# A change to a kernel

A Trainium2 kernel in Tile for eight cores. Each change is traced through the code before it is run; then its result is given, and at the end why.

## The inputs

From the reference program:

~~~python
kernel_name = 'mk_cond_seq_d2_seqx_r8_a4cafb'
~~~

The reference program's inputs, by name, type and shape, before any split over the cores:

~~~text
x: bfloat16 [16, 128, 128]
cond_1024: bfloat16 [16, 128]
L0_cond_W_ada: bfloat16 [128, 768]
L0_cond_b_ada: bfloat16 [768]
L0_cond_Wq: bfloat16 [128, 128]
L0_cond_bq: bfloat16 [128]
L0_cond_Wk: bfloat16 [128, 128]
L0_cond_bk: bfloat16 [128]
L0_cond_Wv: bfloat16 [128, 128]
L0_cond_bv: bfloat16 [128]
L0_cond_Wo: bfloat16 [128, 128]
L0_cond_bo: bfloat16 [128]
L0_cond_W1: bfloat16 [128, 512]
L0_cond_b1: bfloat16 [512]
L0_cond_W2: bfloat16 [512, 128]
L0_cond_b2: bfloat16 [128]
L1_cond_W_ada: bfloat16 [128, 128]
L1_cond_b_ada: bfloat16 [128]
L1_cond_ln1_g: bfloat16 [128]
L1_cond_ln1_b: bfloat16 [128]
L1_cond_Wqkv: bfloat16 [3072, 128]
L1_cond_qn_g: bfloat16 [64]
L1_cond_qn_b: bfloat16 [64]
L1_cond_kn_g: bfloat16 [64]
L1_cond_kn_b: bfloat16 [64]
L1_cond_Wout: bfloat16 [128, 1024]
L1_cond_mlp_g: bfloat16 [128]
L1_cond_mlp_b: bfloat16 [128]
L1_cond_Wgate: bfloat16 [8, 128]
L1_cond_fc1s: bfloat16 [8, 512, 128]
L1_cond_b1s: bfloat16 [8, 512]
L1_cond_fc2s: bfloat16 [8, 128, 512]
L1_cond_b2s: bfloat16 [8, 128]
~~~

## The kernel

This version passes the check below.

~~~python
import math
import numpy as np
import concourse.bass as bass
from concourse import mybir
dt = mybir.dt
F32, F32R, BF, F16 = dt.float32, dt.float32r, dt.bfloat16, dt.float16
AF = mybir.ActivationFunctionType
OP = mybir.AluOpType
AX = mybir.AxisListType
EPS = 1e-5
NPASS = 6
NT = 32
def input_shard_spec():
    m = ("core_a", "core_b", "hbm")
    return {"x": (m, None, None), "cond_1024": (m, None)}
CB = []
STEP = []
def consts():
    import ml_dtypes
    p = np.arange(128)
    idm = np.eye(128, dtype=np.float32)
    blk = (p[:, None] // 64 == p[None, :] // 64).astype(np.float32) / 64
    ns0 = np.zeros((128, 4), np.float32)
    ns1 = np.zeros((128, 8), np.float32)
    for c in range(4):
        ns0[32 * np.arange(4) + 24 + c, c] = -1
    for c in range(8):
        ns1[64 * np.arange(2) + c, c] = -1
    e0 = (p[:, None] == 0).astype(np.float32)
    b2 = (p[:, None] // 64 == np.arange(2)[None, :]).astype(np.float32) / 64
    parts = [idm, idm - blk, np.ones((128, 128), np.float32), ns0, ns1, e0, b2]
    CB.clear()
    o = 0
    for q in parts:
        CB.append((o, o + q.shape[1]))
        o += q.shape[1]
    parts.append(np.zeros((128, o % 2), np.float32))
    f = np.stack([-((p % 32 >= 16) & (p % 32 < 24)).astype(np.float32), -((p % 32 >= 8) & (p % 32 < 16)).astype(np.float32), p + 1.0, 0 * p], 1)
    return np.concatenate(parts, 1).astype(ml_dtypes.bfloat16), f.astype(np.float32)
def selconst():
    import ml_dtypes
    s = np.zeros((32, 16, 128), np.float32)
    for c in range(16):
        for t in range(2):
            s[2 * c + t, c, 64 * t:64 * t + 64] = 1
    return s.astype(ml_dtypes.bfloat16)
def rowconst():
    w, out = 1.0 + 1e-6, []
    for k in range(NPASS):
        s = np.float32(w / (NT + 1))
        STEP.append(float(s))
        out.append((np.arange(NT) + 1).astype(np.float32) * s)
        w = float(s) * (1 + 1e-5)
    return np.broadcast_to(np.concatenate(out)[None, :], (128, NT * NPASS)).astype(np.float32).copy()
def bc(ap, dim, n):
    a = ap.unsqueeze(dim)
    shape = list(a.shape)
    shape[dim] = n
    return a.broadcast_to(shape)
def kernel(tc, ins, outs):
    nc = tc.nc
    V, S, G, T = nc.vector, nc.scalar, nc.gpsimd, nc.tensor
    L0 = lambda k: ins["L0_cond_" + k]
    L1 = lambda k: ins["L1_cond_" + k]
    RG = [list(range(8))]
    with tc.sbuf_pool(name="c", bufs=1) as cp, tc.sbuf_pool(name="w", bufs=2) as wp, tc.psum_pool(name="ps", bufs=1) as pp:
        def sb(shape, dtype, name):
            return cp.tile(shape, dtype, name=name)
        wz = sb([128, 512], BF, "wz")
        V.memset(wz[:].bitcast(dt.uint32), 0)
        def ps(b, dtype=F32):
            return pp.tile([128, 512 if dtype == F32 else 1024], dtype, name="ps%d" % b, tag="ps%d" % b, bufs=3 if b < 2 else 2)
        def row(h):
            return h[:].unsqueeze(0)
        def mm(out, lhsT, rhs, st, sp):
            T.matmul(out, lhsT, rhs, start=st, stop=sp)
        x = sb([128, 2, 128], BF, "x")
        nc.sync.dma_start(out=x[:], in_=ins["x"].rearrange("b n d -> n b d"))
        wada = sb([128, 768], BF, "wada")
        rowsA = sb([8, 128], BF, "rowsA")
        nc.scalar.dma_start(out=rowsA[0:2, :], in_=ins["cond_1024"][:, :])
        nc.scalar.dma_start(out=wada[:], in_=L0("W_ada")[:, :])
        nc.scalar.dma_start(out=rowsA[2:8, :], in_=L0("b_ada")[:].rearrange("(r d) -> r d", d=128))
        S.preload_act_table_set("natural_log_exp_and_others")
        ci, cf = consts()
        cbt = sb([128, ci.shape[1]], BF, "cbt")
        nc.sync.dma_start(out=cbt[:], in_=nc.inline_tensor(ci, name="constb")[:, :])
        cft = sb([128, cf.shape[1]], F32, "cft")
        wqkvo = sb([128, 4, 128], BF, "wqkvo")
        for i, k in enumerate(("Wq", "Wk", "Wv", "Wo")):
            nc.sync.dma_start(out=wqkvo[:, i, :], in_=L0(k)[:, :])
            if i == 1:
                nc.sync.dma_start(out=cft[:], in_=nc.inline_tensor(cf, name="constf")[:, :])
        epsc = sb([128, 1], F32, "epsc")
        G.memset(epsc[:], EPS)
        mhalf = sb([128, 1], F32, "mhalf")
        G.memset(mhalf[:], -0.5)
        brow = sb([128, 1280], BF, "brow")
        G.memset(brow[:].bitcast(dt.uint32), 0)
        off = {}
        o = 0
        for k, h, n in (("bq", L0("bq"), 128), ("bv", L0("bv"), 128), ("b_ada", L0("b_ada"), 768), ("bo", L0("bo"), 128), ("b2", L0("b2"), 128)):
            off[k] = o
            G.dma_start(out=brow[0:1, o:o + n], in_=row(h))
            o += n
        w1 = sb([128, 512], BF, "w1")
        nc.sync.dma_start(out=w1[:], in_=L0("W1")[:, :])
        w2 = sb([128, 4, 128], BF, "w2")
        nc.sync.dma_start(out=w2[:], in_=L0("W2").rearrange("(c p) d -> p c d", p=128))
        wpad = sb([128, 2, 16, 32], BF, "wpad")
        G.memset(wpad[:].rearrange("p a h e -> p (a h e)").bitcast(dt.uint32), 0)
        bqpad = sb([128, 16, 32], BF, "bqpad")
        G.memset(bqpad[:].rearrange("p h e -> p (h e)").bitcast(dt.uint32), 0)
        rowsB = sb([128, 128], BF, "rowsB")
        G.memset(rowsB[:].bitcast(dt.uint32), 0)
        cB = {}
        r = 0
        cB["b1"] = r
        G.dma_start(out=rowsB[r:r + 4, :], in_=L0("b1")[:].rearrange("(r d) -> r d", d=128))
        r += 4
        wqkv = sb([128, 16, 128], BF, "wqkv")
        for g in range(2):
            nc.sync.dma_start(out=wqkv[:, 8 * g:8 * g + 8, :], in_=L1("Wqkv")[1024 * g:1024 * g + 1024, :].rearrange("(c p) d -> p c d", p=128))
        for k, h in (("lb_ada", L1("b_ada")), ("ln1_g", L1("ln1_g")), ("ln1_b", L1("ln1_b")), ("mlp_g", L1("mlp_g")), ("mlp_b", L1("mlp_b"))):
            cB[k] = r
            nc.sync.dma_start(out=rowsB[r:r + 1, :], in_=row(h))
            r += 1
        for k in ("qn_b", "kn_g"):
            cB[k] = r
            nc.sync.dma_start(out=rowsB[r:r + 1, :].rearrange("r (t d) -> r t d", t=2), in_=bc(row(L1(k)), 1, 2))
            r += 1
        cB["wg"] = r
        nc.sync.dma_start(out=rowsB[r:r + 8, :], in_=L1("Wgate")[:, :])
        r += 8
        cB["b1s"] = r
        nc.sync.dma_start(out=rowsB[r:r + 32, :], in_=L1("b1s").rearrange("e (c d) -> (e c) d", d=128))
        r += 32
        grow = sb([128, 2, 64], BF, "grow")
        V.memset(grow[:].rearrange("p a d -> p (a d)").bitcast(dt.uint32), 0)
        nc.sync.dma_start(out=grow[0:1, 0, :], in_=row(L1("qn_g")))
        nc.sync.dma_start(out=grow[0:1, 1, :], in_=row(L1("kn_g")))
        sel = sb([128, 16, 128], BF, "sel")
        G.memset(sel[:].rearrange("p c d -> p (c d)").bitcast(dt.uint32), 0)
        nc.sync.dma_start(out=sel[0:32, :, :], in_=nc.inline_tensor(selconst(), name="constsel")[:, :, :])
        STEP.clear()
        rows = sb([128, NPASS, NT], F32, "rows")
        nc.sync.dma_start(out=rows[:].rearrange("p k t -> p (k t)"), in_=nc.inline_tensor(rowconst(), name="constrow")[:, :])
        wada1 = sb([128, 128], BF, "wada1")
        nc.sync.dma_start(out=wada1[:], in_=L1("W_ada")[:, :])
        browS = sb([128, 1024], BF, "browS")
        wvT = sb([128, 1, 1024], BF, "wvT")
        nc.sync.dma_start_transpose(out=wvT[:], in_=L1("Wqkv")[2048:3072, :])
        wout = sb([128, 8, 128], BF, "wout")
        nc.sync.dma_start(out=wout[:], in_=L1("Wout").rearrange("d (c p) -> d c p", p=128))
        woT = sb([128, 8, 128], BF, "woT")
        nc.sync.dma_start_transpose(out=woT[:], in_=L1("Wout")[:, :])
        fc1T = sb([128, 1, 4096], BF, "fc1T")
        nc.sync.dma_start_transpose(out=fc1T[:], in_=L1("fc1s").rearrange("e h d -> (e h) d"))
        fc2T = sb([128, 4, 1024], BF, "fc2T")
        nc.sync.dma_start_transpose(out=fc2T[:], in_=L1("fc2s").rearrange("e d h -> (e d) h"))
        idb, cen, onesb, nsel0, nsel1, e0c, blk2 = (cbt[:, o0:o1] for o0, o1 in CB)
        mq, mkk, t128 = (cft[:, i:i + 1] for i in range(3))
        id32 = sb([128, 128], F32, "id32")
        V.tensor_copy(id32[:], idb)
        id16 = sb([128, 128], F16, "id16")
        V.tensor_copy(id16[:], idb)
        e0b = e0c.broadcast_to([128, 128])
        def ln_stats(src, pool=False):
            st = wp.tile([128, 6], F32, name="st")
            ag = wp.tile([128, 2], F32, name="ag")
            rs = wp.tile([128, 1], F32, name="rs")
            V.bn_stats(st[:], src)
            V.bn_aggr(ag[:], st[:])
            if pool:
                G.tensor_scalar(rs[:], ag[:, 1:2], EPS, None, OP.add)
                G.tensor_tensor(rs[:], rs[:], mhalf[:], OP.pow)
            else:
                S.activation(rs[:], ag[:, 1:2], AF.Ln, bias=epsc[:])
                S.activation(rs[:], rs[:], AF.Exp, scale=-0.5)
            return ag, rs
        def ln_apply(src, dst, s):
            V.tensor_scalar(dst, src, s[0][:, 0:1], s[1][:], OP.subtract, OP.mult)
        def mod_hilo(b, src, scale, shift, name, act):
            p = ps(b)
            T.transpose(p[:, 0:128], src, id32[:])
            h32 = wp.tile([128, 128], F32, name="h32")
            hi = sb([128, 128], F16, name + "hi%d" % b)
            lo = sb([128, 128], F16, name + "lo%d" % b)
            if act:
                S.activation(h32[:], p[:, 0:128], AF.Identity, bias=shift, scale=scale)
            else:
                V.tensor_scalar(h32[:], p[:, 0:128], scale, shift, OP.mult, OP.add)
            V.tensor_copy(hi[:], h32[:])
            V.tensor_tensor(lo[:], h32[:], hi[:], OP.subtract)
            return hi, lo
        ET = mybir.EngineType
        man = tc.manual_schedule(engines={ET.PE, ET.Activation, ET.DVE, ET.Pool})
        man.__enter__()
        def adv(gen, label):
            while next(gen) != label:
                pass
        def warm(n, b=2):
            p = ps(b)
            for i in range(n):
                mm(p[:], wz[:, 0:128], wz[:], True, True)
        warm(7)
        pA = ps(2, BF)
        T.transpose(pA[:, 0:8], rowsA[:], idb[0:8, 0:8])
        colA = sb([128, 8], F32, "colA")
        cT = sb([128, 2], BF, "cT")
        ln0 = [sb([128, 128], F32, "ln0%d" % b) for b in range(2)]
        ln_apply(x[:, 0, :], ln0[0][:], ln_stats(x[:, 0, :]))
        V.tensor_copy(colA[:], pA[:, 0:8])
        V.tensor_copy(cT[:], colA[:, 0:2])
        ln_apply(x[:, 1, :], ln0[1][:], ln_stats(x[:, 1, :]))
        warm(2)
        pada = ps(2)
        for i, ch in enumerate((0, 1, 3, 4)):
            mm(pada[:, 2 * i:2 * i + 2], wada[:, ch * 128:(ch + 1) * 128], cT[:], True, True)
        ada = sb([128, 4, 2], F32, "ada")
        for i, ch in enumerate((0, 1, 3, 4)):
            V.tensor_scalar(ada[:, i, :], pada[:, 2 * i:2 * i + 2], colA[:, 2 + ch:3 + ch], float(i % 2), OP.add, OP.add)
        th = sb([128, 2], F32, "th")
        S.activation(th[:], colA[:, 0:2], AF.Exp, scale=-1.0)
        for i in range(2):
            V.tensor_copy(wpad[:, i, :, 0:24].rearrange("p h (r e) -> p h r e", r=3),
                          bc(wqkvo[:, i, :].rearrange("p (h e) -> p h e", h=16), 2, 3))
        vhi, vlo = sb([128, 2, 16, 9], F16, "vhi"), sb([128, 2, 16, 9], F16, "vlo")
        G.memset(vhi[:], 1.0)
        G.memset(vlo[:], 0.0)
        mx0 = sb([128, 2, 128], BF, "mx0")
        G.memset(mx0[:].rearrange("p b n -> p (b n)").bitcast(dt.uint32), 0)
        selq = sb([128, 8, 128], F16, "selq")
        rTs = [sb([128, 128], F16, "rT%d" % b) for b in range(2)]
        mx1 = sb([128, 2, 128], BF, "mx1")
        sc0 = 1.0 / math.sqrt(8.0)
        x1 = sb([128, 2, 128], F32, "x1")
        x1b = sb([128, 2, 128], F32, "x1b")
        xb = sb([128, 2, 128], F32, "xb")
        wog = sb([128, 2, 128], F32, "wog")
        gate = sb([128, 2, 2, 128], F32, "gate")
        w2g = sb([128, 2, 4, 128], F32, "w2g")
        gb2 = sb([128, 2, 128], F32, "gb2")
        bob2 = sb([128, 2, 128], F32, "bob2")
        def gates():
            pg = ps(2)
            for gi, ch in enumerate((2, 5)):
                for b in range(2):
                    dst = pg[:, (gi * 2 + b) * 128:(gi * 2 + b + 1) * 128]
                    mm(dst, cT[:, b:b + 1].broadcast_to([128, 128]), wada[:, ch * 128:(ch + 1) * 128], True, False)
                    mm(dst, e0b, brow[:, off["b_ada"] + ch * 128:off["b_ada"] + (ch + 1) * 128], False, True)
            pb = ps(2)
            mm(pb[:, 0:256], e0b, brow[:, off["bo"]:off["bo"] + 256], True, True)
            S.copy(gate[:].rearrange("p a b d -> p (a b d)"), pg[:])
            S.copy(bob2[:].rearrange("p a d -> p (a d)"), pb[:, 0:256])
            for b in range(2):
                G.tensor_tensor(wog[:, b, :], wqkvo[:, 3, :], gate[:, 0, b, :], OP.mult)
                G.tensor_tensor(xb[:, b, :], bob2[:, 0, :], gate[:, 0, b, :], OP.mult)
                G.tensor_tensor(xb[:, b, :], xb[:, b, :], x[:, b, :], OP.add)
            for b in range(2):
                G.tensor_tensor(gb2[:, b, :], bob2[:, 1, :], gate[:, 1, b, :], OP.mult)
            for b in range(2):
                G.tensor_tensor(w2g[:, b, :, :], w2[:], bc(gate[:, 1, b, :], 1, 4), OP.mult)
        def attn0(b):
            hi, lo = mod_hilo(b, ln0[b][:], ada[:, 1, b:b + 1], ada[:, 0, b:b + 1], "h0", b == 1)
            yield "h"
            qk = []
            for i, mcol in ((0, mq), (1, mkk)):
                dst = sb([128, 4, 128], F16, "qk%d%d" % (i, b))
                t1 = sb([128, 4, 128], F16, "qkt%d%d" % (i, b))
                p = ps(b)
                for c in range(4):
                    w = wpad[:, i, 4 * c:4 * c + 4, :].rearrange("p h e -> p (h e)")
                    d = p[:, c * 128:(c + 1) * 128]
                    mm(d, w, hi[:], True, False)
                    mm(d, w, lo[:], False, i == 1)
                    if i == 0:
                        mm(d, bqpad[:, 4 * c:4 * c + 4, :].rearrange("p h e -> p (h e)"), e0b, False, True)
                t1v = t1[:].rearrange("p c n -> p (c n)")
                S.copy(t1v, p[:])
                yield "qk"[i] + "p"
                V.scalar_tensor_tensor(dst[:].rearrange("p c n -> p (c n)"), t1v, mcol, p[:], OP.mult, OP.add)
                qk.append(dst)
                yield "qk"[i]
            Qp, Kp = qk
            p = ps(2)
            mm(p[:, 0:128], hi[:], wqkvo[:, 2, :], True, False)
            mm(p[:, 0:128], lo[:], wqkvo[:, 2, :], False, False)
            mm(p[:, 0:128], e0b, brow[:, off["bv"]:off["bv"] + 128], False, True)
            yield "vm"
            pv = p[:, 0:128].rearrange("p (h e) -> p h e", h=16)
            S.copy(vhi[:, b, :, 0:8], pv)
            yield "vh"
            V.tensor_tensor(vlo[:, b, :, 0:8], pv, vhi[:, b, :, 0:8], OP.subtract)
            yield "v"
            PT = sb([128, 4, 4, 128], F16, "PT0%d" % b)
            rsl = [slice(32 * j, 32 * j + 32) for j in range(4)]
            sp = [ps(b), ps(b), ps(b), ps(2)]
            for c in range(4):
                for j in range(4):
                    mm(sp[j][:, c * 128:(c + 1) * 128], Qp[rsl[j], c, :], Kp[rsl[j], c, :], True, True)
            yield "s"
            for j in range(4):
                V.tensor_reduce(mx0[:, b, 32 * j + 24:32 * j + 28], sp[j][:].rearrange("p (c k) -> p c k", c=4), AX.X, OP.max)
                yield "m%d" % j
            pm = ps(b, BF)
            T.transpose(pm[:, 0:128], mx0[:, b, :], idb)
            mT = wp.tile([128, 128], BF, name="mT")
            if b == 0:
                S.copy(mT[:], pm[:, 0:128])
            else:
                V.tensor_copy(mT[:], pm[:, 0:128])
            yield "mT"
            sp = [ps(b), ps(b), ps(b), ps(2)]
            for _ in range(3 - 2 * b):
                mm(sp[0][:], wz[:, 0:128], wz[:], True, True)
            for c in range(4):
                for j in range(4):
                    mm(sp[j][:, c * 128:(c + 1) * 128], Kp[rsl[j], c, :], Qp[rsl[j], c, :], True, False)
                for j in range(4):
                    mm(sp[j][:, c * 128:(c + 1) * 128], nsel0[rsl[j], c:c + 1].broadcast_to([32, 128]), mT[rsl[j], :], False, True)
            yield "st"
            for j in range(4):
                S.activation(PT[:, j, :, :].rearrange("p c q -> p (c q)"), sp[j][:], AF.Exp, scale=sc0)
                yield "e%d" % j
            p = ps(b)
            for j in range(4):
                for c in range(4):
                    h = 4 * c + j
                    mm(p[:, h * 9:(h + 1) * 9], PT[:, j, c, :], vhi[:, b, h, :], True, False)
                    mm(p[:, h * 9:(h + 1) * 9], PT[:, j, c, :], vlo[:, b, h, :], False, True)
            pv = p[:, 0:144].rearrange("p (h e) -> p h e", h=16)
            rc = wp.tile([128, 16], F32, name="rc")
            V.reciprocal(rc[:], pv[:, :, 8])
            O0 = wp.tile([128, 128], F32, name="O0")
            V.tensor_tensor(O0[:].rearrange("p (h e) -> p h e", h=16), pv[:, :, 0:8], bc(rc[:], 2, 8), OP.mult)
            yield "o"
            p = ps(b)
            T.transpose(p[:, 0:128], O0[:], id32[:])
            OT0 = wp.tile([128, 128], F32, name="OT0")
            S.copy(OT0[:], p[:, 0:128])
            yield "t"
            p = ps(b)
            mm(p[:, 0:128], OT0[:], wog[:, b, :], True, True)
            V.tensor_tensor(x1[:, b, :], p[:, 0:128], xb[:, b, :], OP.add)
            yield "x"
        wT = sb([128, 16, 128], F16, "wT")
        def copy(eng, dst, src):
            (S.copy if eng is S else eng.tensor_copy)(dst, src)
        def prep_w_mm(g, b):
            p = ps(b)
            for i in range(4):
                mm(p[:, i * 128:(i + 1) * 128], wqkv[:, 4 * g + i, :], cen, True, True)
            return p
        def prep_w_ev(g, p):
            V.tensor_copy(wT[:, 4 * g:4 * g + 4, :].rearrange("p c n -> p (c n)"), p[:])
        a0, a1 = attn0(0), attn0(1)
        adv(a0, "h")
        warm(1)
        adv(a1, "h")
        warm(3)
        gates()
        G.memset(mx1[:].rearrange("p b n -> p (b n)").bitcast(dt.uint32), 0)
        G.memset(selq[:].rearrange("p c d -> p (c d)").bitcast(dt.uint32), 0)
        for r_ in rTs:
            G.memset(r_[:].bitcast(dt.uint32), 0)
        G.memset(browS[:].bitcast(dt.uint32), 0)
        nc.sync.dma_start(out=browS[0:1, :], in_=L1("b2s")[:, :].rearrange("e d -> (e d)").unsqueeze(0))
        warm(1)
        V.tensor_copy(bqpad[0:1, :, 0:24].rearrange("p h (r e) -> p h r e", r=3),
                      bc(brow[0:1, off["bq"]:off["bq"] + 128].rearrange("p (h e) -> p h e", h=16), 2, 3))
        adv(a0, "qp")
        adv(a0, "q")
        adv(a0, "k")
        adv(a0, "vh")
        adv(a1, "qp")
        adv(a0, "v")
        adv(a1, "q")
        adv(a0, "s")
        adv(a1, "kp")
        adv(a0, "m0")
        adv(a0, "m1")
        adv(a1, "k")
        adv(a1, "vh")
        warm(4, 1)
        adv(a0, "m2")
        adv(a1, "v")
        adv(a0, "m3")
        adv(a1, "s")
        adv(a0, "mT")
        adv(a0, "st")
        for j in range(4):
            adv(a0, "e%d" % j)
        pw0 = prep_w_mm(0, 0)
        for j in range(4):
            adv(a1, "m%d" % j)
        adv(a1, "mT")
        pB = ps(0)
        mm(pB[:, 0:128], rowsB[:], idb, True, True)
        mm(pB[:, 128:256], wada1[:], idb, True, True)
        mm(pB[:, 256:384], e0b, grow[:].rearrange("p a d -> p (a d)"), True, True)
        adv(a1, "st")
        prep_w_ev(0, pw0)
        gk = sb([32, 2, 64], F32, "gk")
        V.tensor_copy(gk[:].rearrange("p a d -> p (a d)"), pB[0:32, 256:384])
        gq = sb([32, 64], F32, "gq")
        V.scalar_tensor_tensor(gq[:], gk[:, 0, :], 0.125, gk[:, 1, :], OP.mult, OP.mult)
        G.tensor_tensor(selq[0:32, :, :].rearrange("p c (t d) -> p (c t) d", t=2), sel[0:32, 0:8, :].rearrange("p c (t d) -> p (c t) d", t=2), bc(gq[:], 1, 16), OP.mult)
        colB = sb([128, 128], F32, "colB")
        V.tensor_copy(colB[:], pB[:, 0:128])
        wada1T = sb([128, 128], F32, "wada1T")
        V.tensor_copy(wada1T[:], pB[:, 128:256])
        wgTb = sb([128, 8], BF, "wgTb")
        V.tensor_copy(wgTb[:], colB[:, cB["wg"]:cB["wg"] + 8])
        V.tensor_scalar(th[:], th[:], 1.0, None, OP.add)
        V.reciprocal(th[:], th[:])
        silu = sb([128, 2], F32, "silu")
        V.tensor_tensor(silu[:], th[:], colA[:, 0:2], OP.mult)
        cb = lambda k, i=0: colB[:, cB[k] + i:cB[k] + i + 1]
        qB = sb([128, 1], F32, "qB")
        V.tensor_scalar(qB[:], cb("qn_b"), cb("kn_g"), 0.125, OP.mult, OP.mult)
        adv(a0, "o")
        pw1 = prep_w_mm(1, 2)
        warm(4, 0)
        for j in range(4):
            adv(a1, "e%d" % j)
        adv(a0, "t")
        prep_w_ev(1, pw1)
        S.preload_act_table_set("gelu_and_others")
        pw = ps(2)
        mm(pw[:, 0:2], wada1T[:], silu[:], True, True)
        adv(a0, "x")
        lnf = [sb([128, 128], F32, "lnf%d" % b) for b in range(2)]
        s0 = ln_stats(x1[:, 0, :], True)
        G.tensor_tensor(x1b[:, 0, :], x1[:, 0, :], gb2[:, 0, :], OP.add)
        sh1 = sb([128, 2], F32, "sh1")
        V.tensor_scalar(sh1[:], pw[:, 0:2], cb("lb_ada"), cb("ln1_b"), OP.add, OP.add)
        adv(a1, "o")
        warm(4)
        ln_apply(x1[:, 0, :], lnf[0][:], s0)
        adv(a1, "t")
        warm(3)
        hl0 = mod_hilo(0, lnf[0][:], ada[:, 3, 0:1], ada[:, 2, 0:1], "h0b", False)
        adv(a1, "x")
        s1 = ln_stats(x1[:, 1, :], True)
        G.tensor_tensor(x1b[:, 1, :], x1[:, 1, :], gb2[:, 1, :], OP.add)
        x2 = sb([128, 2, 128], F32, "x2")
        def ffn1(b, hl):
            hi, lo = hl
            p = ps(b)
            mm(p[:].rearrange("p (c n) -> p c n", c=4), rowsB[:], bc(idb[:, cB["b1"]:cB["b1"] + 4], 2, 128), True, False)
            for c in range(4):
                d = p[:, c * 128:(c + 1) * 128]
                mm(d, w1[:, c * 128:(c + 1) * 128], hi[:], False, False)
                mm(d, w1[:, c * 128:(c + 1) * 128], lo[:], False, c == 3)
            y = sb([128, 4, 128], F32, "y0%d" % b)
            for c2 in range(2):
                S.activation(y[:, 2 * c2:2 * c2 + 2, :].rearrange("p c n -> p (c n)"), p[:, c2 * 256:(c2 + 1) * 256], AF.Gelu)
            return y
        def ffn2(b, y):
            p = ps(b)
            for c in range(4):
                mm(p[:, 0:128], y[:, c, :], w2g[:, b, c, :], c == 0, c == 3)
            V.tensor_tensor(x2[:, b, :], p[:, 0:128], x1b[:, b, :], OP.add)
        x3 = sb([128, 2, 128], F32, "x3")
        wgo = sb([128, 2, 64], F16, "wgo")
        def wgo_prep():
            p = ps(2)
            for c in range(8):
                mm(p[:, c * 8:(c + 1) * 8], wout[:, c, :], wgTb[:], True, True)
            V.tensor_copy(wgo[:, 0, :], p[:, 0:64])
            V.tensor_tensor(wgo[:, 1, :], p[:, 0:64], wgo[:, 0, :], OP.subtract)
        x2T, pgs = {}, {}
        def x2t(b):
            p = ps(b)
            T.transpose(p[:, 0:128], x2[:, b, :], id32[:])
            x2T[b] = sb([128, 128], F32, "x2T%d" % b)
            S.copy(x2T[b][:], p[:, 0:128])
        v1s, h1s = {}, {}
        def vproj(b):
            v1s[b] = sb([128, 1024], F16, "v1%d" % b)
            for g in range(2):
                p = ps(b)
                mm(p[:], h1s[b][:], wvT[:, 0, 512 * g:512 * g + 512], True, True)
                S.copy(v1s[b][:, g * 512:(g + 1) * 512], p[:])
        def attn1(b):
            ln = wp.tile([128, 128], F16, name="lnh")
            s = ln_stats(x2[:, b, :], b == 0)
            yield "ln"
            ln_apply(x2[:, b, :], ln[:], s)
            p = ps(b, F16)
            T.transpose(p[:, 0:128], ln[:], id16[:])
            h1 = sb([128, 128], F16, "h1%d" % b)
            V.tensor_scalar(h1[:], p[:, 0:128], cb("ln1_g"), sh1[:, b:b + 1], OP.mult, OP.add)
            h1s[b] = h1
            yield "h"
            raw = sb([128, 16, 128], F16, "raw%d" % b)
            qk = sb([128, 16, 128], F16, "qkn%d" % b)
            sq = sb([128, 16, 128], BF, "sq%d" % b)
            for u in range(4):
                p = ps(b)
                for i in range(4):
                    mm(p[:, i * 128:(i + 1) * 128], wT[:, 4 * u + i, :], h1[:], True, True)
                rw = raw[:, 4 * u:4 * u + 4, :].rearrange("p c n -> p (c n)")
                sqv = sq[:, 4 * u:4 * u + 4, :].rearrange("p c n -> p (c n)")
                S.copy(rw, p[:])
                if u == 0:
                    G.tensor_tensor(sqv, rw, rw, OP.mult)
                elif u == 3:
                    S.activation(sqv, p[:], AF.Square)
                else:
                    V.tensor_tensor(sqv, rw, rw, OP.mult)
                yield "u%d" % u
            pvv = ps(2)
            for c in (4, 5, 6, 7, 8, 9, 10, 11, 0, 1, 2, 3, 12, 13, 14, 15):
                mm(pvv[:, 2 * c:2 * c + 2], sq[:, c, :], blk2, True, True)
            lr = wp.tile([128, 32], F32, name="lr")
            S.activation(lr[:], pvv[:, 0:32], AF.Ln, bias=epsc[:])
            rr = wp.tile([128, 32], F16, name="rr")
            S.activation(rr[:], lr[:], AF.Exp, scale=-0.5)
            yield "rr"
            p = ps(2, F16)
            T.transpose(p[0:32, 0:128], rr[:], id16[:])
            rT = rTs[b]
            S.copy(rT[0:32, :], p[0:32, 0:128])
            yield "rT"
            def norm(u):
                p = ps(b)
                for i in range(4):
                    c = 4 * u + i
                    mm(p[:, i * 128:(i + 1) * 128], selq[:, c, :] if c < 8 else sel[:, c, :], rT[:], True, True)
                dst = qk[:, 4 * u:4 * u + 4, :].rearrange("p c n -> p (c n)")
                rw = raw[:, 4 * u:4 * u + 4, :].rearrange("p c n -> p (c n)")
                if u == 0:
                    V.tensor_tensor(dst, p[:], rw, OP.mult)
                else:
                    rb = wp.tile([128, 512], F16, name="rb")
                    S.copy(rb[:], p[:])
                    V.tensor_tensor(dst, rb[:], rw, OP.mult)
                if u < 2:
                    V.tensor_scalar(dst, dst, qB[:], None, OP.add)
            hs = [slice(0, 64), slice(64, 128)]
            def smax(g, hp):
                rs_ = slice(64 * hp, 64 * hp + 64)
                p = ps(b)
                for i in range(4):
                    c = 4 * g + i
                    mm(p[:, i * 128:(i + 1) * 128], qk[rs_, c, :], qk[rs_, 8 + c, :], True, True)
                V.tensor_reduce(mx1[:, b, 64 * hp + 4 * g:64 * hp + 4 * g + 4], p[:].rearrange("p (c k) -> p c k", c=4), AX.X, OP.max)
            norm(0)
            norm(2)
            yield "n0"
            norm(1)
            yield "n1"
            smax(0, 0)
            norm(3)
            yield "n2"
            smax(0, 1)
            smax(1, 0)
            yield "s2"
            smax(1, 1)
            yield "s3"
            pm = ps(b, BF)
            T.transpose(pm[:, 0:128], mx1[:, b, :], idb)
            mT = wp.tile([128, 128], BF, name="mT")
            S.copy(mT[:], pm[:, 0:128])
            yield "mT"
            PT = sb([128, 2, 8, 128], F16, "PT1%d" % b)
            On = sb([128, 8, 2, 64], F16, "On%d" % b)
            OT = sb([128, 8, 128], F16, "OT%d" % b)
            def st(g):
                sp = [ps(b), ps(b)]
                for i in range(4):
                    c = 4 * g + i
                    for hp in range(2):
                        mm(sp[hp][:, i * 128:(i + 1) * 128], qk[hs[hp], 8 + c, :], qk[hs[hp], c, :], True, False)
                    for hp in range(2):
                        mm(sp[hp][:, i * 128:(i + 1) * 128], nsel1[hs[hp], c:c + 1].broadcast_to([64, 128]), mT[hs[hp], :], False, True)
                for hp in range(2):
                    S.activation(PT[:, hp, 4 * g:4 * g + 4, :].rearrange("p c q -> p (c q)"), sp[hp][:], AF.Exp)
            def av(g):
                po = ps(b)
                pz = ps(2)
                for hp in range(2):
                    for i in range(4):
                        c = 4 * g + i
                        h = 2 * c + hp
                        mm(po[:, (2 * i + hp) * 64:(2 * i + hp + 1) * 64], PT[:, hp, c, :], v1s[b][:, h * 64:(h + 1) * 64], True, True)
                        mm(pz[:, 2 * i + hp:2 * i + hp + 1], PT[:, hp, c, :], onesb[:, 0:1], True, True)
                rz = wp.tile([128, 8], F32, name="rz")
                V.reciprocal(rz[:], pz[:, 0:8])
                V.tensor_tensor(On[:, 4 * g:4 * g + 4, :, :].rearrange("p c t d -> p (c t) d"), po[:].rearrange("p (h d) -> p h d", h=8), bc(rz[:], 2, 64), OP.mult)
            def tr(g):
                p = ps(b, F16)
                for i in range(4):
                    T.transpose(p[:, i * 128:(i + 1) * 128], On[:, 4 * g + i, :, :].rearrange("p t d -> p (t d)"), id16[:])
                (V.tensor_copy if b == 0 else S.copy)(OT[:, 4 * g:4 * g + 4, :].rearrange("p c n -> p (c n)"), p[:, 0:512])
            st(0)
            yield "st0"
            st(1)
            yield "st1"
            av(0)
            yield "av0"
            av(1)
            yield "av1"
            tr(0)
            yield "tr0"
            tr(1)
            yield "tr1"
            pgs[b] = ps(2)
            mm(pgs[b][:, 0:8], x2T[b][:], colB[:, cB["wg"]:cB["wg"] + 8], True, False)
            for c in range(8):
                for i in range(2):
                    mm(pgs[b][:, 0:8], OT[:, c, :], wgo[:, i, c * 8:(c + 1) * 8], False, c == 7 and i == 1)
            yield "lg"
            p = ps(b)
            for c in range(8):
                mm(p[:, 0:128], OT[:, c, :], woT[:, c, :], c == 0, c == 7)
            V.tensor_tensor(x3[:, b, :], p[:, 0:128], x2[:, b, :], OP.add)
            yield "x"
        y0 = ffn1(0, hl0)
        pw2 = prep_w_mm(2, 2)
        warm(2)
        ln_apply(x1[:, 1, :], lnf[1][:], s1)
        hl1 = mod_hilo(1, lnf[1][:], ada[:, 3, 1:2], ada[:, 2, 1:2], "h0b", False)
        prep_w_ev(2, pw2)
        ffn2(0, y0)
        b0, b1 = attn1(0), attn1(1)
        adv(b0, "ln")
        y1 = ffn1(1, hl1)
        S.preload_act_table_set("natural_log_exp_and_others")
        adv(b0, "h")
        pw3 = prep_w_mm(3, 2)
        prep_w_ev(3, pw3)
        ffn2(1, y1)
        adv(b0, "u0")
        adv(b1, "ln")
        adv(b0, "u1")
        warm(1)
        adv(b1, "h")
        adv(b0, "u2")
        adv(b0, "u3")
        adv(b1, "u0")
        warm(1)
        adv(b0, "rr")
        adv(b1, "u1")
        adv(b0, "rT")
        adv(b1, "u2")
        warm(1)
        adv(b1, "u3")
        adv(b0, "n0")
        warm(1)
        adv(b0, "n1")
        adv(b1, "rr")
        adv(b0, "n2")
        adv(b1, "rT")
        warm(1)
        adv(b0, "s2")
        adv(b1, "n0")
        warm(1)
        adv(b0, "s3")
        x2t(0)
        wgo_prep()
        vproj(0)
        adv(b1, "n1")
        warm(1)
        adv(b0, "mT")
        adv(b1, "n2")
        x2t(1)
        vproj(1)
        adv(b0, "st0")
        adv(b1, "s2")
        adv(b0, "st1")
        adv(b1, "s3")
        warm(1)
        adv(b0, "av0")
        adv(b1, "mT")
        warm(1)
        adv(b1, "st0")
        adv(b0, "av1")
        adv(b0, "tr0")
        warm(1)
        adv(b1, "st1")
        adv(b0, "tr1")
        adv(b1, "av0")
        adv(b1, "av1")
        gT = sb([128, 256], BF, "gT")
        pr = sb([128, 16], F32, "pr")
        prv = pr[:].rearrange("p (e b) -> p e b", e=8)
        ge = sb([128, 2, 8], F32, "ge")
        gm, gs, gr = (sb([128, 2], F32, n) for n in ("gm", "gs", "gr"))
        lo_ = sb([128, NPASS + 1], F32, "lo_")
        G.memset(lo_[:, 0:1], -2e-9)
        def gate_b(b):
            V.tensor_reduce(gm[:, b:b + 1], pgs[b][:, 0:8], AX.X, OP.max, negate=True)
            S.activation(ge[:, b, :], pgs[b][:, 0:8], AF.Exp, bias=gm[:, b:b + 1], accum_out=gs[:, b:b + 1])
        def gate_c(b):
            V.reciprocal(gr[:, b:b + 1], gs[:, b:b + 1])
            V.tensor_scalar(prv[:, :, b], ge[:, b, :], gr[:, b:b + 1], None, OP.mult)
        lnb = [sb([128, 128], BF, "lnb%d" % b) for b in range(2)]
        def ln_t(b):
            p = (ps(0) if b == 0 else F[2])[:].bitcast(BF)
            T.transpose(p[:, 0:128], lnb[b][:], idb)
            V.tensor_scalar(gT[:, b * 128:(b + 1) * 128], p[:, 0:128], cb("mlp_g"), cb("mlp_b"), OP.mult, OP.add)
        adv(b0, "lg")
        adv(b0, "x")
        adv(b1, "tr0")
        adv(b1, "tr1")
        gate_b(0)
        sm0 = ln_stats(x3[:, 0, :])
        warm(3, 0)
        adv(b1, "lg")
        gate_c(0)
        ln_apply(x3[:, 0, :], lnb[0][:], sm0)
        gate_b(1)
        S.preload_act_table_set("gelu_apprx_tanh_and_others")
        adv(b1, "x")
        st1 = wp.tile([128, 6], F32, name="st")
        ag1 = wp.tile([128, 2], F32, name="ag")
        rs1 = wp.tile([128, 1], F32, name="rs")
        V.bn_stats(st1[:], x3[:, 1, :])
        gate_c(1)
        V.bn_aggr(ag1[:], st1[:])
        pex = sb([128, 16], F32, "pex")
        with tc.collective(replica_groups=RG, shared_outs=[pex[:]], sems=1) as cc:
            (recv,) = cc.sems
            inc = cc.remote_dma_broadcast_einops(pex[:].rearrange("p (r b) -> p r b", r=8), pr[:], remote_sem=recv, rearrange="R p (S b) -> S p R b")
            ln_t(0)
            G.tensor_scalar(rs1[:], ag1[:, 1:2], EPS, None, OP.add)
            G.tensor_tensor(rs1[:], rs1[:], mhalf[:], OP.pow)
            sm1 = (ag1, rs1)
            cc.wait_inc(recv, inc, acquire=[pex[:]])
        Y = [[ps(b), None] for b in range(2)]
        F = [ps(b) for b in range(2)] + [ps(2)]
        for b in range(2):
            Y[b][1] = ps(b)
        cx = ps(2)
        C = [cx[:, 256:384], F[1][:, 0:128]]
        acts = {}
        YB = [Y[0][0], Y[1][0], Y[0][1], Y[1][1]]
        def yv(b, e0, e1):
            if e0 < 4:
                return YB[b][:, e0 * 128:e1 * 128]
            o = 2 * b - 4 - 2 * (e0 // 6)
            return YB[e0 // 2][:, (e0 + o) * 128:(e1 + o) * 128]
        def ybias(hf):
            for b in range(2):
                if hf == 0:
                    mm(YB[b][:], e0b, browS[:, 0:512], True, False)
                else:
                    mm(YB[2 + b][:].rearrange("p (b n) -> p b n", b=2), e0b, bc(browS[:, 512 + 256 * b:768 + 256 * b], 1, 2), True, False)
        PB = (15,)
        def fc1(u):
            e, c2 = divmod(u, 2)
            act = wp.tile([128, 2, 256], BF, name="act", bufs=6)
            acts[u] = act
            c = 2 * u
            f = F[u % 3]
            pe = u in PB
            if pe:
                r0 = cB["b1s"] + c
                mm(f[:].rearrange("p (c n) -> p c n", c=2), rowsB[:], bc(idb[:, r0:r0 + 2], 2, 256), True, False)
            for i in range(2):
                mm(f[:, i * 256:(i + 1) * 256], fc1T[:, 0, (c + i) * 128:(c + i + 1) * 128], gT[:], not pe, not pe or i == 1)
            if pe:
                S.activation(act[:].rearrange("p c n -> p (c n)"), f[:], AF.Gelu_apprx_tanh)
            else:
                for i in range(2):
                    S.activation(act[:, i, :], f[:, i * 256:(i + 1) * 256], AF.Gelu_apprx_tanh, bias=cb("b1s", c + i))
        def fc2(u):
            e, c2 = divmod(u, 2)
            last = c2 == 1 and (e == 3 or e == 5 or e == 7)
            for b in range(2):
                for i in range(2):
                    mm(yv(b, e, e + 1), acts[u][:, i, b * 128:(b + 1) * 128],
                       fc2T[:, 2 * c2 + i, 128 * e:128 * e + 128], False, last and i == 1 and (e == 3 or b == 1))
        ind = sb([128, 16, NT], BF, "ind")
        vp = [pex] + [sb([128, 16], F32, "vp%d" % k) for k in range(1, NPASS)]
        junk = sb([128, NT], BF, "junk")
        row1 = sb([128, 1], F32, "row1")
        cnts = sb([128, NPASS], F32, "cnts")
        def cmph(k, c):
            V.tensor_tensor(ind[:, c:c + 8, :], bc(vp[k][:, c:c + 8], 2, NT), bc(rows[:, k, :], 1, 8), OP.is_ge)
        def cmp(k):
            for c in (0, 8):
                cmph(k, c)
        def cnt(k):
            d = cx[:, k * NT:(k + 1) * NT]
            for c in range(16):
                mm(d, onesb, ind[:, c, :], c == 0, c == 15)
            V.tensor_scalar(junk[:], d, 256.0, None, OP.is_ge, OP.add, accum_out=cnts[:, k:k + 1])
            if k < NPASS - 1:
                V.scalar_tensor_tensor(vp[k + 1][:], cnts[:, k:k + 1].broadcast_to([128, 16]), -STEP[k], vp[k][:], OP.mult, OP.add)
                cmp(k + 1)
            if k == 0:
                V.tensor_scalar(row1[:], cnts[:, 0:1], STEP[0], None, OP.mult)
            else:
                V.tensor_scalar(lo_[:, k:k + 1], cnts[:, k:k + 1], STEP[k], lo_[:, k - 1:k], OP.mult, OP.add)
        def fc1h(u, b):
            if u not in acts:
                acts[u] = wp.tile([128, 2, 256], BF, name="act", bufs=6)
            p = F[u % 3][:, b * 256:(b + 1) * 256]
            r0 = cB["b1s"] + 2 * u
            ts = slice(b * 128, (b + 1) * 128)
            mm(p.rearrange("p (c n) -> p c n", c=2), rowsB[:], bc(idb[:, r0:r0 + 2], 2, 128), True, False)
            for i in range(2):
                mm(p[:, i * 128:(i + 1) * 128], fc1T[:, 0, (2 * u + i) * 128:(2 * u + i + 1) * 128], gT[:, ts], False, i == 1)
            S.activation(acts[u][:, :, ts], p.rearrange("p (c n) -> p c n", c=2), AF.Gelu_apprx_tanh)
        ybias(0)
        ybias(1)
        fc1h(0, 0)
        fc1h(1, 0)
        fc1h(2, 0)
        fc1h(3, 0)
        cmph(0, 0)
        ln_apply(x3[:, 1, :], lnb[1][:], sm1)
        cmph(0, 8)
        fc1h(4, 0)
        ln_t(1)
        def run(prog):
            for w in prog.split():
                f, args = w[0], [int(t) for t in w[1:].split(",")]
                {"h": fc1h, "u": fc1, "f": fc2, "n": cnt}[f](*args)
        run("n0 h0,1 h1,1 h2,1 f0 n1 h3,1 h4,1 f1 u5 n2 u6 f2 u7 f3 n3 u8 f4 u9 f5 n4 u10 f6 u11 f7 n5")
        V.tensor_tensor(lo_[:, NPASS:NPASS + 1], lo_[:, NPASS - 1:NPASS], row1[:], OP.add)
        thx = sb([128, 8], F32, "thx")
        with tc.collective(replica_groups=RG, shared_outs=[thx[:]], sems=1) as cc:
            (recv,) = cc.sems
            inc = cc.remote_dma_broadcast_einops(thx[:], lo_[:, NPASS:NPASS + 1], remote_sem=recv, repeat="R p f -> S p (R f)")
            cc.wait_inc(recv, inc, acquire=[thx[:]])
        run("u12 f8 u13 f9 u14 f10 f11 u15 f12")
        wgt = sb([128, 8, 2], F32, "wgt")
        V.tensor_tensor(wgt[:], prv, bc(thx[:], 2, 2), OP.is_ge)
        V.tensor_tensor(wgt[:], wgt[:], prv, OP.mult)
        mine = [sb([128, 128], BF, "mine%d" % b) for b in range(2)]
        every = [sb([128, 8, 128], BF, "every%d" % b) for b in range(2)]
        yw = [sb([128, 8, 128], F16, "yw%d" % b) for b in range(2)]
        def scale(b, e0, e1, act=False):
            src = yv(b, e0, e1)
            if act:
                for e in range(e0, e1):
                    S.activation(yw[b][:, e, :], src[:, (e - e0) * 128:(e - e0 + 1) * 128], AF.Copy, scale=wgt[:, e, b:b + 1])
            else:
                V.tensor_tensor(yw[b][:, e0:e1, :], src.rearrange("p (e d) -> p e d", d=128), bc(wgt[:, e0:e1, b], 2, 128), OP.mult)
        def gather(b, e0, e1):
            for e in range(e0, e1):
                mm(C[b], id16[:], yw[b][:, e, :], e == 0, e == 7)
        scale(0, 0, 4)
        scale(1, 0, 4)
        scale(0, 4, 6)
        scale(1, 4, 6)
        gather(0, 0, 4)
        run("f13")
        gather(1, 0, 4)
        run("f14 f15")
        scale(0, 6, 8)
        scale(1, 6, 8, True)
        gather(0, 4, 6)
        gather(1, 4, 6)
        gather(0, 6, 8)
        V.tensor_tensor(mine[0][:], C[0], x3[:, 0, :], OP.add)
        gather(1, 6, 8)
        V.tensor_tensor(mine[1][:], C[1], x3[:, 1, :], OP.add)
        man.__exit__(None, None, None)
        with tc.collective(replica_groups=RG, shared_outs=[every[0][:], every[1][:]], sems=2) as cc:
            inc = [cc.remote_dma_broadcast_einops(every[b][:], mine[b][:], remote_sem=cc.sems[b], repeat="R p f -> S p R f") for b in range(2)]
            for b in range(2):
                cc.wait_inc(cc.sems[b], inc[b], acquire=[every[b][:]])
        for b in range(2):
            nc.sync.dma_start(out=outs[0].rearrange("(r b) n d -> b n r d", r=8)[b], in_=every[b][:])
~~~

## The check

Each version is built for the chip and then run in the instruction-level simulator with its race detector on. The run must end, and the outputs must be finite and agree with the reference within bounds. A version can fail by a data race, a semaphore race, a deadlock, NaN or inf, wrong values, a read of memory that it has not written, or a refusal by the build. The simulator fills memory that was never written with NaN and refuses most reads of bytes that still belong to an earlier tile. Tile gives a tile its slot at its first write; tiles of one tag take their slots in the order in which the code first writes them, while other ready work may be reordered; a deadlock over slots is found when the kernel is built.

## Change 1, to the kernel above

~~~diff
--- before.py
+++ after.py
@@ -10,11 +10,11 @@
 EPS = 1e-5
 NPASS = 6
 NT = 32
+DELTA = 1.0 / 64
 def input_shard_spec():
     m = ("core_a", "core_b", "hbm")
     return {"x": (m, None, None), "cond_1024": (m, None)}
 CB = []
-STEP = []
 def consts():
     import ml_dtypes
     p = np.arange(128)
@@ -45,13 +45,8 @@
             s[2 * c + t, c, 64 * t:64 * t + 64] = 1
     return s.astype(ml_dtypes.bfloat16)
 def rowconst():
-    w, out = 1.0 + 1e-6, []
-    for k in range(NPASS):
-        s = np.float32(w / (NT + 1))
-        STEP.append(float(s))
-        out.append((np.arange(NT) + 1).astype(np.float32) * s)
-        w = float(s) * (1 + 1e-5)
-    return np.broadcast_to(np.concatenate(out)[None, :], (128, NT * NPASS)).astype(np.float32).copy()
+    t = np.repeat(np.arange(NT) + 1, 16)
+    return np.broadcast_to(t[None, :], (128, NT * 16)).astype(np.float16).copy()
 def bc(ap, dim, n):
     a = ap.unsqueeze(dim)
     shape = list(a.shape)
@@ -142,9 +137,8 @@
         sel = sb([128, 16, 128], BF, "sel")
         G.memset(sel[:].rearrange("p c d -> p (c d)").bitcast(dt.uint32), 0)
         nc.sync.dma_start(out=sel[0:32, :, :], in_=nc.inline_tensor(selconst(), name="constsel")[:, :, :])
-        STEP.clear()
-        rows = sb([128, NPASS, NT], F32, "rows")
-        nc.sync.dma_start(out=rows[:].rearrange("p k t -> p (k t)"), in_=nc.inline_tensor(rowconst(), name="constrow")[:, :])
+        rows = sb([128, NT, 16], F16, "rows")
+        nc.sync.dma_start(out=rows[:].rearrange("p t c -> p (t c)"), in_=nc.inline_tensor(rowconst(), name="constrow")[:, :])
         wada1 = sb([128, 128], BF, "wada1")
         nc.sync.dma_start(out=wada1[:], in_=L1("W_ada")[:, :])
         browS = sb([128, 1024], BF, "browS")
@@ -690,13 +684,15 @@
         ge = sb([128, 2, 8], F32, "ge")
         gm, gs, gr = (sb([128, 2], F32, n) for n in ("gm", "gs", "gr"))
         lo_ = sb([128, NPASS + 1], F32, "lo_")
-        G.memset(lo_[:, 0:1], -2e-9)
+        G.memset(lo_[:, 0:1], -2e-9 * NT)
+        c32 = sb([128, 16], F32, "c32")
+        G.memset(c32[:], float(NT))
         def gate_b(b):
             V.tensor_reduce(gm[:, b:b + 1], pgs[b][:, 0:8], AX.X, OP.max, negate=True)
             S.activation(ge[:, b, :], pgs[b][:, 0:8], AF.Exp, bias=gm[:, b:b + 1], accum_out=gs[:, b:b + 1])
         def gate_c(b):
             V.reciprocal(gr[:, b:b + 1], gs[:, b:b + 1])
-            V.tensor_scalar(prv[:, :, b], ge[:, b, :], gr[:, b:b + 1], None, OP.mult)
+            V.tensor_scalar(prv[:, :, b], ge[:, b, :], gr[:, b:b + 1], float(NT), OP.mult, OP.mult)
         lnb = [sb([128, 128], BF, "lnb%d" % b) for b in range(2)]
         def ln_t(b):
             p = (ps(0) if b == 0 else F[2])[:].bitcast(BF)
@@ -749,7 +745,7 @@
                     mm(YB[b][:], e0b, browS[:, 0:512], True, False)
                 else:
                     mm(YB[2 + b][:].rearrange("p (b n) -> p b n", b=2), e0b, bc(browS[:, 512 + 256 * b:768 + 256 * b], 1, 2), True, False)
-        PB = (15,)
+        PB = (13, 15)
         def fc1(u):
             e, c2 = divmod(u, 2)
             act = wp.tile([128, 2, 256], BF, name="act", bufs=6)
@@ -774,28 +770,32 @@
                 for i in range(2):
                     mm(yv(b, e, e + 1), acts[u][:, i, b * 128:(b + 1) * 128],
                        fc2T[:, 2 * c2 + i, 128 * e:128 * e + 128], False, last and i == 1 and (e == 3 or b == 1))
-        ind = sb([128, 16, NT], BF, "ind")
+        ind = sb([128, NT, 16], BF, "ind")
         vp = [pex] + [sb([128, 16], F32, "vp%d" % k) for k in range(1, NPASS)]
+        v16 = [sb([128, 16], F16, "v16%d" % k) for k in range(NPASS)]
         junk = sb([128, NT], BF, "junk")
-        row1 = sb([128, 1], F32, "row1")
         cnts = sb([128, NPASS], F32, "cnts")
-        def cmph(k, c):
-            V.tensor_tensor(ind[:, c:c + 8, :], bc(vp[k][:, c:c + 8], 2, NT), bc(rows[:, k, :], 1, 8), OP.is_ge)
-        def cmp(k):
-            for c in (0, 8):
-                cmph(k, c)
-        def cnt(k):
+        SPLIT = 12
+        def cmph(k, c0, c1):
+            V.tensor_tensor(ind[:, :, c0:c1], bc(v16[k][:, c0:c1], 1, NT), rows[:, :, c0:c1], OP.is_ge)
+        def cnt(k, c0, c1):
             d = cx[:, k * NT:(k + 1) * NT]
-            for c in range(16):
-                mm(d, onesb, ind[:, c, :], c == 0, c == 15)
-            V.tensor_scalar(junk[:], d, 256.0, None, OP.is_ge, OP.add, accum_out=cnts[:, k:k + 1])
+            for c in range(c0, c1):
+                mm(d, onesb, ind[:, :, c], c == 0, c == 15)
+        def cnta(k):
+            cnt(k, 0, SPLIT)
+        def cntb(k):
+            cnt(k, SPLIT, 16)
+            V.tensor_scalar(junk[:], cx[:, k * NT:(k + 1) * NT], 256.0, -DELTA, OP.is_ge, OP.add, accum_out=cnts[:, k:k + 1])
             if k < NPASS - 1:
-                V.scalar_tensor_tensor(vp[k + 1][:], cnts[:, k:k + 1].broadcast_to([128, 16]), -STEP[k], vp[k][:], OP.mult, OP.add)
-                cmp(k + 1)
-            if k == 0:
-                V.tensor_scalar(row1[:], cnts[:, 0:1], STEP[0], None, OP.mult)
-            else:
-                V.tensor_scalar(lo_[:, k:k + 1], cnts[:, k:k + 1], STEP[k], lo_[:, k - 1:k], OP.mult, OP.add)
+                for v in (v16, vp):
+                    V.scalar_tensor_tensor(v[k + 1][:], vp[k][:], cnts[:, k:k + 1], c32[:], OP.subtract, OP.mult)
+                cmph(k + 1, 0, SPLIT)
+                cmph(k + 1, SPLIT, 16)
+                if 2 <= k + 1 < NPASS - 1:
+                    V.tensor_scalar(vp[k + 1][:], vp[k + 1][:], 1000.0, -1000.0, OP.min, OP.max)
+            if k > 0:
+                V.tensor_scalar(lo_[:, k:k + 1], cnts[:, k:k + 1], float(NT) ** -k, lo_[:, k - 1:k], OP.mult, OP.add)
         def fc1h(u, b):
             if u not in acts:
                 acts[u] = wp.tile([128, 2, 256], BF, name="act", bufs=6)
@@ -812,26 +812,27 @@
         fc1h(1, 0)
         fc1h(2, 0)
         fc1h(3, 0)
-        cmph(0, 0)
+        V.tensor_copy(v16[0][:], pex[:])
         ln_apply(x3[:, 1, :], lnb[1][:], sm1)
-        cmph(0, 8)
+        cmph(0, 0, SPLIT)
+        cmph(0, SPLIT, 16)
+        ln_t(1)
         fc1h(4, 0)
-        ln_t(1)
         def run(prog):
             for w in prog.split():
                 f, args = w[0], [int(t) for t in w[1:].split(",")]
-                {"h": fc1h, "u": fc1, "f": fc2, "n": cnt}[f](*args)
-        run("n0 h0,1 h1,1 h2,1 f0 n1 h3,1 h4,1 f1 u5 n2 u6 f2 u7 f3 n3 u8 f4 u9 f5 n4 u10 f6 u11 f7 n5")
-        V.tensor_tensor(lo_[:, NPASS:NPASS + 1], lo_[:, NPASS - 1:NPASS], row1[:], OP.add)
+                {"h": fc1h, "u": fc1, "f": fc2, "a": cnta, "b": cntb}[f](*args)
+        run("a0 b0 h0,1 h1,1 h2,1 a1 b1 h3,1 h4,1 f0 a2 b2 u5 f1 u6 a3 b3 f2 u7 f3 a4 b4 u8 f4 u9 a5 b5")
+        V.tensor_tensor(lo_[:, NPASS:NPASS + 1], lo_[:, NPASS - 1:NPASS], cnts[:, 0:1], OP.add)
         thx = sb([128, 8], F32, "thx")
         with tc.collective(replica_groups=RG, shared_outs=[thx[:]], sems=1) as cc:
             (recv,) = cc.sems
             inc = cc.remote_dma_broadcast_einops(thx[:], lo_[:, NPASS:NPASS + 1], remote_sem=recv, repeat="R p f -> S p (R f)")
             cc.wait_inc(recv, inc, acquire=[thx[:]])
-        run("u12 f8 u13 f9 u14 f10 f11 u15 f12")
+        run("f5 u10 f6 u11 f7 u12 f8 u13 f9 u14 f10 u15 f11 f12")
         wgt = sb([128, 8, 2], F32, "wgt")
         V.tensor_tensor(wgt[:], prv, bc(thx[:], 2, 2), OP.is_ge)
-        V.tensor_tensor(wgt[:], wgt[:], prv, OP.mult)
+        V.scalar_tensor_tensor(wgt[:], wgt[:], 1.0 / NT, prv, OP.mult, OP.mult)
         mine = [sb([128, 128], BF, "mine%d" % b) for b in range(2)]
         every = [sb([128, 8, 128], BF, "every%d" % b) for b in range(2)]
         yw = [sb([128, 8, 128], F16, "yw%d" % b) for b in range(2)]
@@ -852,11 +853,12 @@
         gather(0, 0, 4)
         run("f13")
         gather(1, 0, 4)
-        run("f14 f15")
+        run("f14")
+        gather(0, 4, 6)
+        gather(1, 4, 6)
+        run("f15")
         scale(0, 6, 8)
         scale(1, 6, 8, True)
-        gather(0, 4, 6)
-        gather(1, 4, 6)
         gather(0, 6, 8)
         V.tensor_tensor(mine[0][:], C[0], x3[:, 0, :], OP.add)
         gather(1, 6, 8)
~~~

### Trace

1. Inventory, in diff order.
- `DELTA = 1/64` is added and `STEP` goes. `rowconst` now gives fp16 `[128, 512]`, value t repeated 16 times, and `rows` is `[128,32,16]` F16.
- `lo_[:,0]` becomes -6.4e-8, `c32` is new and filled with 32, and `gate_c` multiplies by 32 as well.
- `PB` gains 13.
- `ind` is `[128,32,16]` and `v16[0..5]` are new F16 tiles. `row1` and `cmp` go. `cmph`/`cnt` split at column 12, and the count's accumulator instruction gets scalar2 `-DELTA`. The residual becomes (v-c)*32 with a clamp.
- `ln_t(1)` moves ahead of `fc1h(4,0)`. Both `run` programs are reordered, the final sum uses `cnts[:,0:1]`, `wgt` is scaled by 1/32, and two gathers move ahead of `f15`.

2. Constants and names. `np.repeat(arange+1, 16)` has 512 entries, matching "p t c" of `[32,16]`, and the dtype is fp16 on both sides of the DMA, so no cast occurs on the sync queue. Remaining uses of `STEP`, `row1`, `cmp`: the removed lines held all of them. `c32` is written by `G.memset` before any `cntb`. `v16[0]` is written by `V.tensor_copy(v16[0][:], pex[:])`, after `cc.wait_inc(recv, inc, acquire=[pex[:]])`. `v16[k+1]` is written in `cntb(k)` before `cmph(k+1, ...)`. Every name has a writer.

3. Compare shapes. `bc(v16[k][:, 0:12], 1, 32)` is `[128,32,12]`, and the `rows` and `ind` slices are the same shape. The second part is `[128,32,4]`. Both inputs are in SBUF at partition 0, so they start in one quadrant. The result 0/1 is exact in bf16. The matmul reads `ind[:, :, c]`, 32 elements with step 16, into `cx` columns 32k..32k+31. For k=5 these are 160..191, below `C[0]` at 256.

4. Does the split of the count break accumulation? `cnta` issues c=0..11 with start at 0, and `cntb` issues c=12..15 with stop at 15. The program always has "aK bK" adjacent, so no other start lands in the `cx` bank between them. The threshold instruction reads the bank after c=15, and the next `cnta` waits for the new `ind`. The group stays whole.

5. Accumulator instruction. The passing form is `256.0, None, OP.is_ge, OP.add`, so op1 is the reduction. With scalar2 = -1/64 two readings exist. As an initial value, c = C - 1/64. If subtracted from each of 32 elements, c = C - 0.5. The Trainium skill does not say which. Under the second reading the residual window would be 16..48 against thresholds 1..32, and the search would saturate. Under the first, the window must be checked against fp16 rounding, next.

6. Window under c = C - 1/64. fp16 spacing in [16,32) is 1/64, so a value can round up by at most 1/128 to reach C. Let v* be the 256th largest value. Then v* >= C - 1/128 and v* < C+1. The next residual is (v* - C + 1/64)*32, between 0.25 and 32.5. Count 0 is possible when it is below 1, and then c = -1/64 and the next residual is still positive. Count 32 is possible at 32.5, and then the next residual is about 16.5. The invariant holds on every pass. The value 1/64 fits exactly twice the rounding bound, which matches the initial-value reading.

7. fp16 overflow? `vp[1]` reaches at most (32+1/64)*32 = 1024.5 in size. `v16[2]` is about ±33,800, below 65504. `vp[2]` is then clamped to ±1000 by `2 <= k + 1 < NPASS - 1`, so `v16[3]` is at most about 33,000 in size, and likewise `v16[4]` and `v16[5]`, as `vp[3]` and `vp[4]` are clamped. Clamped values stay above 32 or below 1. No inf arises.

8. Operand order. `scalar_tensor_tensor(v[k+1], vp[k], cnts, c32, subtract, mult)` gives (vp - cnt)*32, and cnt is a `[128,1]` fp32 scalar. The v16 write comes first and reads `vp[k]`, not yet overwritten. Near v* the subtractions are exact in fp32: with v0 around 4 to 16, its grid is 2^-21 to 2^-20 and the multipliers are powers of two. `vp[5]` is written and never read, which is harmless.

9. Threshold rebuild. `lo_[k] = cnts[k]*32^-k + lo_[k-1]` for k=1..5, and then `cnts[:,0]` is added. The unrolled residual is 32^5*(v0 - sum of c_j 32^-j), so the sum lies below v* by at most about 32^-5 = 3e-8, plus 6.4e-8. Intermediate rounding near 1 adds a few 3e-8 terms. At v0 >= 4 half an ulp is 2.4e-7 or more, so the sum normally rounds to v* itself. `prv` carries the same factor 32, and `wgt` removes it by `1.0 / NT`. The comparison and weight agree in scale.

10. Activation slots, 6 buffers. u0..u4 come from `fc1h` and u5 takes the sixth. u6 needs `f0`, which precedes it. u7 needs `f1`, u8 `f2`, u9 `f3`, and each precedes. In the second program u10 needs `f4`, u11 `f5`, u12 `f6`, u13 `f7`, u14 `f8`, u15 `f9`, and all are earlier. Every f0..f15 occurs once, and f0 follows `h0,1`, f1..f4 their second halves. No slot cycle.

11. `ln_t(1)` earlier. It transposes into `F[2]`, last used by `fc1h(2,0)`, whose activation read is tracked on that tile. `fc1h(4,0)` uses `F[1]`. `lnb[1]` is written by `ln_apply`, issued before on VectorE. VectorE's first item there waits only for `pex`, as the removed `cmph(0,0)` did. `gT[:,128:256]` is written before `h0,1`. This closes.

12. `PB` with 13. `F[1]`, bias matmul over all 512 columns with start, then two halves without. `r0` = 19+26 = 45, so the slice 45:47 is inside `idb`. The activation reads the whole bank after the stop.

13. Moved gathers. `gather(b,4,6)` reads `yw` from `scale(b,4,6)`, issued earlier. `scale(b,4,6)` reads `YB[2]`, complete after f11. Destinations are `cx` and `F[1]`. The last `fc1` on `F[1]` is u13, before `gather(1,0,4)`'s start. `f15` writes `YB[3]`, a different bank. `scale(b,6,8)` remains after f15, and `gather(b,6,8)` after that. No partial sum is cleared.

14. Weighing. No race, slot cycle, unwritten read or illegal shape was found. The riskiest new access is the accumulator instruction with `-DELTA`. The arithmetic closes under the initial-value reading, and the fp16 margin is sized for it. The residual risk is wrong values if the scalar applies per element, or a builder refusal. The forecast is a pass.

Verdict before the run: it passes the check (chance of passing: 83 in 100).

### Result

The version passed the check.

## Why change 1 passed

A near version produced NaN or inf:

~~~text
concourse.bass_interp.WorkerFailure: Worker process crashed during simulation: 1 (exit code 1), 2 (exit code 1), 3 (exit code 1), 4 (exit code 1), 5 (exit code 1), 6 (exit code 1), 7 (exit code 1), 8 (exit code 1)
Worker 1 raised bass_rust.NonfiniteError: v163_1383 has 46176 nonfinite elements, 93.9453125%
(The other workers' errors are in this exception's `raised`, and on stderr.)
~~~

From that version to this one:

~~~diff
--- before.py
+++ after.py
@@ -793,4 +793,6 @@
                 cmph(k + 1, 0, SPLIT)
                 cmph(k + 1, SPLIT, 16)
+                if 2 <= k + 1 < NPASS - 1:
+                    V.tensor_scalar(vp[k + 1][:], vp[k + 1][:], 1000.0, -1000.0, OP.min, OP.max)
             if k > 0:
                 V.tensor_scalar(lo_[:, k:k + 1], cnts[:, k:k + 1], float(NT) ** -k, lo_[:, k - 1:k], OP.mult, OP.add)
~~~

The weakest place is the fp16 copy of the residual, which grows 32-fold per pass. `gate_c` scales the probabilities by `float(NT)`, so they lie in 0..32. Pass 1 reaches at most (32 + 1/64)·32 = 1024.5, and pass 2 about 33,800 in size, below fp16's 65504. Without a clamp, `v16[3]` = (`vp[2]` - count)·32 can reach about a million, and any `vp[2]` beyond roughly 2,050 overflows. The line `V.tensor_scalar(vp[k + 1][:], vp[k + 1][:], 1000.0, -1000.0, OP.min, OP.max)` acts on `vp[2]`, `vp[3]` and `vp[4]` before the next `cntb` reads them, so the later copies stay within (1000 + 32)·32 = 33,024. A clamped value stays above threshold 32 or below threshold 1, so its comparisons do not change.

The near version differs only in that clamp. Its 46,176 nonfinite elements at 93.9453125% mean an operand of 49,152 = 128·32·12 elements, the shape of `bc(v16[k][:, c0:c1], 1, NT)` for the 12-column part. Divided by the 32-fold broadcast, 1,443 of 1,536 values were nonfinite. The message names `v163_1383`, and the code names its fp16 tiles `"v16%d" % k`, so the tile is `v16[3]`: pass 3, the first where overflow is possible. The deciding rule, range against growth, comes from the code; the message shows that the values of `v16[3]` were nonfinite and that the simulator refused them.

On a chip. No chip run of this version is shown, and a pass in the simulator leaves that open.

The trace in hindsight. Step 7 decided it: it bounds `v16[2]` near 33,800 and names the clamp that keeps `v16[3]` to `v16[5]` finite, exactly the near version's missing line. One small slip is in step 11: "waits only for `pex`, as the removed `cmph(0,0)` did"; the removed compare also read `rows`, without effect here. Step 5 left the meaning of `-DELTA` open, and step 6 took the initial-value reading from the fit with fp16 rounding. The pass supports that reading, since a per-element subtraction would give c = C - 0.5 and a residual window of 16 to 48 against thresholds 1 to 32. Step 9 assumes v0 >= 4 at the cut, which no printed line shows.

To carry over. When a search that rescales its residual each pass moves a compared copy to fp16, bound that copy pass by pass against 65504, including values far from the threshold, and check that any clamp comes before the next read and leaves every comparison unchanged.
